# Layer-normalised selective state-space scan plus top-two expert mixture with residual

A Trainium2 kernel in raw Bass, and a series of changes to it. Each change is traced through the code, then its result is given.

The sequence is cut into 8 chunks of 512 rows, and every engine runs its own `main(c)` of 16 slots per chunk, with a hardware loop that takes two chunks per turn in the middle of the run. While chunk `c` goes through its 16-state scan, the same slots prepare chunk `c + 1`: normalisation, routing, the projections and the softplus. TensorE places its front jobs in three rotating PSUM banks through `bank_for`, which waits until the previous job on the bank has been read. Sync moves rows through DRAM, Pool and the Vector engine share the products, ACT makes the decays, and the Vector engine scans. Only semaphores order the engines, and `Chunk.count` turns a chunk's place in the run into the value to wait for.

## The inputs

The reference program's inputs, by name, type and shape:

~~~text
L0_attn_x: float32 [2, 2048, 128]
L0_attn_W_in: float32 [128, 512]
L0_attn_b_in: float32 [512]
L0_attn_W_x: float32 [256, 32]
L0_attn_b_x: float32 [32]
L0_attn_W_dt: float32 [256, 256]
L0_attn_b_dt: float32 [256]
L0_attn_W_out: float32 [256, 128]
L0_attn_b_out: float32 [128]
L0_attn_A_log: float32 [256, 16]
L0_attn_D_param: float32 [256]
L0_ffn_router_w: float32 [128, 8]
L0_ffn_router_b: float32 [8]
L0_ffn_routed_w1: float32 [8, 128, 64]
L0_ffn_routed_w3: float32 [8, 128, 64]
L0_ffn_routed_w2: float32 [8, 64, 128]
L0_ffn_shared_w1: float32 [2, 128, 64]
L0_ffn_shared_w3: float32 [2, 128, 64]
L0_ffn_shared_w2: float32 [2, 64, 128]
~~~

## The kernel

This version passes the check below. Parts that the changes do not touch are left out, as marked.

~~~python
import concourse.bass as bass
from concourse import mybir
from contextlib import ExitStack
F32 = mybir.dt.float32
BF16 = mybir.dt.bfloat16
U32 = mybir.dt.uint32
ALU = mybir.AluOpType
ACT = mybir.ActivationFunctionType
EXP_LN_SET = "natural_log_exp_and_others"
P = 128
BATCH, SEQ, D = 2, 2048, 128
INNER, STATES = 256, 16
KD = INNER // P
EXPERTS, SHARED, H = 8, 2, 64
EPT = P // H
RT = EXPERTS // EPT
ET = (EXPERTS + SHARED) // EPT
CHUNK = 512
NT = CHUNK // P
CHUNKS = BATCH * SEQ // CHUNK
CPB = SEQ // CHUNK
PARTS = 3
BC = 2 * STATES
SPREAD = PARTS * (BC + EXPERTS)
EPS = 1e-5
BIG = 3.4028234e38
POOL_B = [1, 3, 5, 7, 10, 12, 14]
DVE_B = [s for s in range(STATES) if s not in POOL_B]
POOL_B_LAST = [5, 11]
DVE_C_LAST = [STATES - 3, STATES - 1]
C_RING, Y_RING, B_RING, BX_DVE_RING, BX_POOL_RING, H_RING = 4, 4, 2, 3, 2, 8
assert 2 * len(POOL_B) % BX_POOL_RING == 0 and 2 * len(DVE_B) % BX_DVE_RING == 0
assert 2 * len(POOL_B) % B_RING == 0
N_FIRST, N_WEIGHTS, N_SMALL = 3, 13 + PARTS, 4
ACT_STEPS, DVE_STEPS = 2 * 4, 2 * 2
SLOT = {"T0": 6, "R0": 7, "Z0": 8, "Z1": 8, "Z2": 9, "Z3": 9, "O0": 10, "A0": 10, "X0": 11, "D0": 12, "D1": 13,
        "O1": 15, "O2": 16, "O3": 16, "A1": 17, "A2": 17, "A3": 18, "A4": 18, "M0": 19, "M1": 19,
        "G0": 20, "M2": 20, "G1": 21, "G2": 21, "M3": 21, "G3": 22, "M4": 22}
JOBS = list(SLOT)
JOB_BANKS = 3
JOBS[1:1] = ["--", "--"]
JOBS.insert(JOBS.index("D1") + 1, "--")
assert len(JOBS) % JOB_BANKS == 0
BANK = {job: i % JOB_BANKS for i, job in enumerate(JOBS)}
LOAD_B, SPREAD_B, BX, DECAY, SCAN, LOAD_C, TIMES_C, SUM = 0, 0, -1, -3, -4, -4, -6, -8
STATS, RSTD, NORM, FINISH_Y, TOP2, DIFF, RATIO, TOTAL, GATES, SILU_XZ = 2, 2, 4, 7, 8, 8, 9, 10, 10, 10
SAVE_BC, REST_1, PART_2, REST_2, DTU, SILU_UP = 13, 13, 14, 15, (14, 15), 19
LOAD_X, LOAD_RESIDUAL, SEND = 8, 7, 5
class Chunk:
    def __init__(self, k, turn=None):
        self.k, self.turn, self.parity = k, turn, k % 2
    def __add__(self, d):
        return Chunk(self.k + d, self.turn)
    def count(self, per, more):
        v = per * self.k + more
        return v if self.turn is None else self.turn * (2 * per) + v
    @property
    def index(self):
        return self.count(1, 0)
    def since(self, k):
        return self.turn is not None or self.k >= k
    @property
    def last(self):
        return self.turn is None and self.k == CHUNKS - 1
    @property
    def pool_b(self):
        return POOL_B_LAST if self.last else POOL_B
    @property
    def dve_b(self):
        return [s for s in range(STATES) if s not in self.pool_b]
    @property
    def dve_c(self):
        return DVE_C_LAST if self.last else []
    def pool_c_before(self, s):
        return len([i for i in range(s) if i not in self.dve_c])
    @property
    def first(self):
        return self.turn is None and self.k == 0
    @property
    def real(self):
        return self.turn is not None or 0 <= self.k < CHUNKS
def ring_slot(c, per, k, ring):
    return (per * c.k + k) % ring
def ring_fills(c, per, k, ring):
    fills = (per * c.k + k) // ring + 1
    return fills if c.turn is None else c.turn * (2 * per // ring) + fills
class Steps:
    def __init__(self):
        self.n, self.turn, self.per = 0, None, 0
    def next(self):
        self.n += 1
        return self.n if self.turn is None else self.turn * self.per + self.n
    def enter(self, turn, per):
        self.turn, self.per, self.base = turn, per, self.n
    def leave(self, turns):
        assert self.n - self.base == self.per, (self.n - self.base, self.per)
        self.n, self.turn = self.base + turns * self.per, None
# ... lines 98 to 110 left out
def job_lives(n, job):
    return n.turn is not None or (0 <= n.k - 2 < CHUNKS - 1 if job[0] == "O" else n.real)
def at_state(c, slot, ahead):
    return c + (slot + ahead) // STATES, (slot + ahead) % STATES
def mixed_layer_program(nc, x, W_in, b_in, W_x, b_x, W_dt, b_dt, W_out, b_out, A_log, D_param,
# ... lines 116 to 120 left out
    with ctx:
        def sb(name, shape, dt=F32):
            return ctx.enter_context(nc.sbuf_tensor(name, shape, dt))
        def pb(name, shape):
            return ctx.enter_context(nc.psum_tensor(name, shape, F32))
        def sem(name):
            return ctx.enter_context(nc.semaphore(name))
# ... lines 128 to 168 left out
        diff = sb("diff", [P, NT])
        ratio = sb("ratio", [P, NT])
        total = sb("total", [P, NT])
        gate = sb("gate", [P, NT, 2])
        pick = sb("pick", [P, NT, 2, EXPERTS])
        gates3 = sb("gates3", [P, NT, PARTS, EXPERTS])
        xz = sb("xz", [P, 2, 2 * KD, CHUNK])
        up = sb("up", [P, ET, CHUNK])
        hid = sb("hid", [P, 2, ET, CHUNK])
        bc_sb = sb("bc_sb", [BC, CHUNK])
        part = sb("part", [SPREAD, CHUNK], BF16)
        parts = sb("parts", [SPREAD, 2, CHUNK], BF16)
        soft = sb("soft", [P, KD, CHUNK])
        dt = sb("dt", [P, 2, KD, CHUNK])
        dtu = sb("dtu", [P, 2, KD, CHUNK])
        yz = sb("yz", [P, KD, CHUNK])
        out_sb = sb("out_sb", [P, NT, D])
        carry = sb("carry", [P, KD, STATES])
        h_ring = sb("h_ring", [P, KD, H_RING, CHUNK])
# ... lines 188 to 224 left out
        s_pick = sem("picks_weighted")
        s_gates = sem("gates_ready")
        s_Z = sem("in_proj_done")
        s_xz = sem("in_proj_read")
        s_A = sem("w1_done")
        s_up = sem("w1_read")
        s_silu = sem("silu_done")
        s_upsilu = sem("up_silu_done")
        s_X = sem("x_dbl_done")
        s_biased = sem("x_dbl_biased")
        s_xdbl = sem("bc_copied")
        s_p1 = sem("part1_ready")
        s_r1 = sem("rest1_ready")
        s_p2 = sem("part2_ready")
        s_parts = sem("parts_ready")
        s_D = sem("dt_proj_done")
        s_soft = sem("softplus_ready")
        s_dt = sem("dt_ready")
        s_dtu = sem("dtu_ready")
        s_M = sem("w3_done")
        s_hid = sem("hid_ungated")
        s_gated = sem("hid_gated")
        s_Bps = sem("b_spread")
        s_Gps = sem("gate_spread")
        s_saved = sem("bc_saved")
        s_Bsb = [sem(f"b_loaded_{i}") for i in range(B_RING)]
# ... lines 251 to 266 left out
        block = ctx.enter_context(nc.Block())
        def whole_run(eng, main, steps=None, per=0, first=1, last=CHUNKS - 2):
            chunks = [Chunk(k) for k in range(-1, CHUNKS + 1)]
            pairs = (last - first + 1) // 2
            for c in chunks[:first + 1]:
                main(c)
            with eng.Fori(0, pairs) as turn:
                if steps:
                    steps.enter(turn, per)
                main(Chunk(first, turn))
                main(Chunk(first + 1, turn))
                if steps:
                    steps.leave(pairs)
            for c in chunks[last + 2:]:
                main(c)
        @block.sync
        def _(sp):
            def load_x(c):
                if c.since(2):
                    sp.wait_ge(s_xn, c.count(1, -1))
                sp.dma_start(x_t[:, c.parity], x_v[c.index]).then_inc(s_x[c.parity], 16)
            def load_residual(c):
                if c.since(1):
                    sp.wait_ge(s_sent, c.count(16, 0))
                sp.dma_start(x_res[:], x_v[c.index]).then_inc(s_res, 16)
            def send(c):
                sp.wait_ge(s_out, c.count(NT, NT))
                sp.dma_start(out_v[c.index], out_sb[:]).then_inc(s_sent, 16)
            def save_bc(n):
                sp.wait_ge(s_xdbl, n.count(1, 1))
                sp.dma_start(bc_rows[n.parity], bc_sb[:]).then_inc(s_saved, 16)
            def load_b(c, s):
                k = c.pool_b.index(s)
                if k == 0 and c.turn is None:
                    sp.wait_ge(s_saved, c.count(16, 16))
                if k >= B_RING or c.since(1):
                    sp.wait_ge(s_bxp, c.count(len(POOL_B), k + 1 - B_RING))
                i = ring_slot(c, len(POOL_B), k, B_RING)
                sp.dma_start(b_sb[:, i], bc_rows[c.parity, s:s + 1, :].to_broadcast([P, CHUNK])
                             ).then_inc(s_Bsb[i], 16)
            def load_c(c, s):
                if s >= C_RING or c.since(1):
                    sp.wait_ge(s_hc, c.count(STATES, s + 1 - C_RING))
                sp.dma_start(c_sb[:, s % C_RING],
                             bc_rows[c.parity, STATES + s:STATES + s + 1, :].to_broadcast([P, CHUNK])
                             ).then_inc(s_Csb[s % C_RING], 16)
            def main(c):
                n = c + 1
                for slot in range(STATES):
                    d, s = at_state(c, slot, LOAD_C)
                    if d.real:
                        load_c(d, s)
                    d, s = at_state(c, slot, LOAD_B)
                    if d.real and s in d.pool_b:
                        load_b(d, s)
                    if slot == SEND and (c + -2).real:
                        send(c + -2)
                    if slot == SAVE_BC and n.real:
                        save_bc(n)
                    if slot == LOAD_X and (n + 1).real and (n + 1).since(2):
                        load_x(n + 1)
                    if slot == LOAD_RESIDUAL and (c + -1).real:
                        load_residual(c + -1)
            load_x(Chunk(0))
            sp.dma_start(ident[:], ident_c).then_inc(s_ident, 16)
            for dst, src in [
                (w_r[:], router_w), (w_in[:], W_in), (iota[:], iota_c),
            ]:
                sp.dma_start(dst, src).then_inc(s_first, 16)
            for dst, src in [
                (w1[:, 0:EXPERTS, :], routed_w1.rearrange("e d h -> d e h")),
# ... lines 338 to 348 left out
            ]:
                sp.dma_start(dst, src).then_inc(s_weights, 16)
            load_x(Chunk(1))
            whole_run(sp, main, first=2, last=CHUNKS - 3)
            send(Chunk(CHUNKS - 1))
            sp.wait_ge(s_sent, 16 * CHUNKS)
            sp.wait_ge(s_saved, 16 * CHUNKS)
        @block.gpsimd
        def _(pool):
            def inverse_deviation(n):
                pool.wait_ge(s_stats, n.count(1, 1))
                pool.tensor_tensor(minus_mean[:], mean_var[:, :, 0], minus_one[:], ALU.mult)
                pool.tensor_tensor(var_eps[:], mean_var[:, :, 1], eps[:], ALU.add).then_inc(s_vareps, 1)
                pool.wait_ge(s_vareps, n.count(1, 1))
                pool.tensor_tensor(rstd[:], var_eps[:], minus_half[:], ALU.pow).then_inc(s_rstd, 1)
                pool.wait_ge(s_rstd, n.count(1, 1))
                pool.tensor_tensor(shift[:], minus_mean[:], rstd[:], ALU.mult).then_inc(s_shift, 1)
            def wide(ap):
                return ap.unsqueeze(3).to_broadcast([P, NT, 2, EXPERTS])
            def second_less_first(n):
                pool.wait_ge(s_top, n.count(1, 1))
                pool.tensor_tensor(diff[:], top[:, :, 1], top[:, :, 0], ALU.subtract).then_inc(s_diff, 1)
                pool.tensor_copy(top_f[:], top_at[:, :, 0:2]).then_inc(s_diff, 1)
            def gates(n):
                pool.wait_ge(s_gate1, n.count(1, 1))
                pool.tensor_tensor(gate[:, :, 1], ratio[:], gate[:, :, 0], ALU.mult).then_inc(s_gate2, 1)
                pool.wait_ge(s_gate2, n.count(1, 1))
                pool.tensor_tensor(pick[:], pick[:], wide(gate[:]), ALU.mult).then_inc(s_pick, 1)
                pool.wait_ge(s_pick, n.count(1, 1))
                for q in range(PARTS):
                    ins = pool.tensor_tensor(gates3[:, :, q], pick[:, :, 0], pick[:, :, 1], ALU.add)
                ins.then_inc(s_gates, 1)
            def make_selectors():
                pool.wait_ge(s_weights, 16 * N_WEIGHTS)
                pool.tensor_copy(selector[:, 0:STATES], rows[:, 0:STATES].unsqueeze(2).to_broadcast([SPREAD, STATES, P])
                                 ).then_inc(s_selector, 1)
                pool.tensor_copy(selector[:, STATES:].rearrange("r j (e h) -> r (j e) h", e=EPT),
                                 rows[:, STATES:].unsqueeze(2).to_broadcast([SPREAD, EXPERTS, H])).then_inc(s_selector, 1)
            def dt_times_u(n, k):
                pool.wait_ge(s_dt, n.count(KD, k + 1))
                pool.tensor_tensor(dtu[:, n.parity, k], dt[:, n.parity, k], xz[:, n.parity, k],
                                   ALU.mult).then_inc(s_dtu, 1)
# ... lines 391 to 404 left out
            def h_times_c(c, s):
                loads = STATES // C_RING
                pool.wait_ge(s_Csb[s % C_RING], c.count(16 * loads, 16 * (s // C_RING + 1)))
                pool.wait_ge(s_scan, c.count(KD * STATES, KD * (s + 1)))
                if s >= Y_RING or c.since(1):
                    pool.wait_ge(s_sum, c.count(STATES, s + 1 - Y_RING))
                pool.tensor_tensor(hc[:, s % Y_RING], h_ring[:, :, s % H_RING],
                                   c_sb[:, s % C_RING].unsqueeze(1).to_broadcast([P, KD, CHUNK]),
                                   ALU.mult).then_inc(s_hc, 1)
            def main(c):
                for slot in range(STATES):
                    n = c + 1
                    d, s = at_state(c, slot, BX)
                    if d.real and s in d.pool_b:
                        bx(d, s)
                    if slot == RSTD and n.real:
                        inverse_deviation(n)
                    if slot == DIFF and n.real:
                        second_less_first(n)
                    if slot == GATES and n.real:
                        gates(n)
                        if n.first:
                            make_selectors()
                    if slot in DTU and n.real:
                        dt_times_u(n, DTU.index(slot))
                    d, s = at_state(c, slot, TIMES_C)
                    if d.real and s not in d.dve_c:
                        h_times_c(d, s)
# ... lines 433 to 441 left out
        def _(act):
            steps = Steps()
            def normalise(n):
                act.wait_ge(s_shift, n.count(1, 1))
                for t in range(NT):
                    ins = nc.scalar.activation(xn[:, t], x_t[:, n.parity, t], ACT.Identity,
                                               scale=rstd[:, t:t + 1], bias=shift[:, t:t + 1])
                ins.then_inc(s_xn, 1)
            def transposed_rows(n):
                act.wait_ge(s_T, n.count(1, 1))
                nc.scalar.copy(xn_t[:], job_ps[BANK["T0"]][:]).then_inc(s_xnT, 1)
            def decay_rates():
                act.wait_ge(s_small, 16 * N_SMALL)
                nc.scalar.activation(a_neg[:], a_log[:], ACT.Exp).then_inc(s_a, 1)
                act.wait_ge(s_a, 1)
                nc.scalar.activation(a_neg[:], a_neg[:], ACT.Copy, scale=-1.0).then_inc(s_a, 1)
            def input_projection(n, m):
                if m == 0 and n.since(2):
                    act.wait_ge(s_yz, n.count(1, -1))
                if m == 0 and n.first:
                    decay_rates()
                act.wait_ge(s_Z, n.count(2 * KD, m + 1))
                nc.scalar.activation(xz[:, n.parity, m], job_ps[BANK[f"Z{m}"]][:], ACT.Identity,
                                     bias=bias_in[:, m:m + 1]).then_inc(s_xz, 1)
            def expert_up(n, j):
                act.wait_ge(s_A, n.count(ET, j + 1))
                nc.scalar.copy(up[:, j], job_ps[BANK[f"A{j}"]][:]).then_inc(s_up, 1)
            def first_part(n):
                ps = job_ps[BANK["X0"]][0:SPREAD, :]
                if n.first:
                    act.wait_ge(s_biasx, 16 * PARTS)
                    act.wait_ge(s_nobias, 1)
                act.wait_ge(s_X, n.count(1, 1))
                nc.scalar.activation(ps, ps, ACT.Identity, bias=bias_x3[:, 0:1]).then_inc(s_biased, 1)
                act.wait_ge(s_biased, n.count(1, 1))
                nc.scalar.copy(bc_sb[:], ps[0:BC, :]).then_inc(s_xdbl, 1)
                nc.scalar.copy(part[:], ps).then_inc(s_p1, 1)
            def second_part(n):
                act.wait_ge(s_r1, n.count(1, 1))
                nc.scalar.copy(part[:], job_ps[BANK["X0"]][0:SPREAD, :]).then_inc(s_p2, 1)
            def softplus_begin(n, k):
                ps = job_ps[BANK[f"D{k}"]]
                act.wait_ge(s_D, n.count(KD, k + 1))
                nc.scalar.activation(soft[:, k], ps[:], ACT.Abs, bias=bias_dt[:, k:k + 1]).then_inc(s_act, 1)
                nc.scalar.activation(ps[:], ps[:], ACT.Relu, bias=bias_dt[:, k:k + 1])
            def softplus_end(n, k):
                act.wait_ge(s_act, steps.next())
                nc.scalar.activation(soft[:, k], soft[:, k], ACT.Exp, scale=-1.0).then_inc(s_act, 1)
                act.wait_ge(s_act, steps.next())
                nc.scalar.activation(soft[:, k], soft[:, k], ACT.Ln, bias=1.0).then_inc(s_soft, 1)
            def silu_xz(n):
                act.wait_ge(s_xz, n.count(2 * KD, 2 * KD))
                u, z = xz[:, n.parity, 0:KD], xz[:, n.parity, KD:]
                nc.scalar.activation(u, u, ACT.Silu).then_inc(s_silu, 1)
                nc.scalar.activation(z, z, ACT.Silu).then_inc(s_silu, 1)
                nc.scalar.preload_act_table_set(EXP_LN_SET)
            def silu_up(n):
                act.wait_ge(s_up, n.count(ET, ET))
                nc.scalar.activation(up[:], up[:], ACT.Silu).then_inc(s_upsilu, 1)
                nc.scalar.preload_act_table_set(EXP_LN_SET)
            def gate_ratio(n):
                act.wait_ge(s_diff, n.count(2, 2))
                nc.scalar.activation(ratio[:], diff[:], ACT.Exp).then_inc(s_ratio, 1)
                act.wait_ge(s_ratio, n.count(1, 1))
                nc.scalar.activation(total[:], ratio[:], ACT.Identity, bias=1.0).then_inc(s_total, 1)
            def decay(c, s):
                if s == 0 and c.first:
                    act.wait_ge(s_a, 2)
                for k in range(KD):
                    if s == 0:
                        act.wait_ge(s_dt, c.count(KD, k + 1))
                    if s > 0 or c.since(1):
                        act.wait_ge(s_scan, c.count(KD * STATES, KD * (s - 1) + k + 1))
                    nc.scalar.activation(decay_ps[:, k], dt[:, c.parity, k], ACT.Exp,
                                         scale=a_neg[:, k, s:s + 1]).then_inc(s_decay, 1)
# ... lines 517 to 532 left out
            def main(c):
                n = c + 1
                for slot in range(STATES):
                    d, s = at_state(c, slot, DECAY)
                    if d.real:
                        decay(d, s)
                    if c.real:
                        evacuate(c, slot + STATES)
                        if slot + STATES == SILU_UP:
                            silu_up(c)
                    if n.real and slot == PART_2:
                        second_part(n)
                    if n.real:
                        evacuate(n, slot)
                        if slot == NORM:
                            normalise(n)
                        if slot == RATIO:
                            gate_ratio(n)
                        if slot == SILU_XZ:
                            silu_xz(n)
# ... lines 553 to 563 left out
        def _(dve):
            V = nc.vector
            steps = Steps()
            def every_tile(ap):
                return ap.unsqueeze(1).to_broadcast([P, NT, EXPERTS])
            def norm_stats(n):
                loaded = 16 * (n.k // 2 + 1)
                dve.wait_ge(s_x[n.parity], loaded if n.turn is None else n.turn * 16 + loaded)
                for t in range(NT):
                    ins = V.bn_stats(stats[:, t], x_t[:, n.parity, t])
                ins.then_inc(s_dve, 1)
                dve.wait_ge(s_dve, steps.next())
                V.memset(seat[:], 0.0)
                for t in range(NT):
                    ins = V.bn_aggr(mean_var[:, t], stats[:, t])
                ins.then_inc(s_stats, 1)
            def route_top(n):
# ... lines 581 to 584 left out
                V.tensor_tensor(logits[:], job_ps[BANK["R0"]][:, 0:NT * EXPERTS].rearrange("p (t e) -> p t e", t=NT),
                                every_tile(bias_r[:]), ALU.add).then_inc(s_logits, 1)
                dve.wait_ge(s_logits, n.count(1, 1))
                V.memset(seat[:], 0.0)
                for t in range(NT):
                    ins = V.max(top[:, t], logits[:, t])
                ins.then_inc(s_dve, 1)
                dve.wait_ge(s_dve, steps.next())
                V.memset(seat[:], 0.0)
                for t in range(NT):
                    ins = V.max_index(top_at[:, t], top[:, t], logits[:, t])
                ins.then_inc(s_top, 1)
            def first_gate(n):
                dve.wait_ge(s_total, n.count(1, 1))
                V.tensor_tensor(pick[:], iota[:].unsqueeze(1).unsqueeze(1).to_broadcast([P, NT, 2, EXPERTS]),
                                top_f[:].unsqueeze(3).to_broadcast([P, NT, 2, EXPERTS]), ALU.is_equal)
                V.reciprocal(gate[:, :, 0], total[:]).then_inc(s_gate1, 1)
            def take_part_1(n):
                ps = job_ps[BANK["X0"]][0:SPREAD, :]
                if n.first:
                    dve.wait_ge(s_weights, 16 * N_WEIGHTS)
                dve.wait_ge(s_saved, n.count(16, 16))
                dve.wait_ge(s_p1, n.count(1, 1))
                V.scalar_tensor_tensor(ps, part[:], part_mask[:, 0:1], ps, ALU.mult, ALU.add).then_inc(s_r1, 1)
            def take_part_2(n):
                dve.wait_ge(s_p2, n.count(1, 1))
                V.scalar_tensor_tensor(parts[:, n.parity], part[:], part_mask[:, 1:2], job_ps[BANK["X0"]][0:SPREAD, :],
                                       ALU.mult, ALU.add).then_inc(s_parts, 1)
            def softplus_sum(n, k):
                dve.wait_ge(s_soft, n.count(KD, k + 1))
                V.tensor_tensor(dt[:, n.parity, k], job_ps[BANK[f"D{k}"]][:], soft[:, k], ALU.add).then_inc(s_dt, 1)
            def hidden(n, j):
                if j == 0:
                    dve.wait_ge(s_upsilu, n.count(1, 1))
                dve.wait_ge(s_M, n.count(ET, j + 1))
                V.tensor_tensor(hid[:, n.parity, j], job_ps[BANK[f"M{j}"]][:], up[:, j], ALU.mult).then_inc(s_hid, 1)
            def gated(n, j):
                dve.wait_ge(s_Gps, n.count(RT, j + 1))
                dve.wait_ge(s_hid, n.count(ET, j + 1))
                V.tensor_tensor(hid[:, n.parity, j], job_ps[BANK[f"G{j}"]][:], hid[:, n.parity, j],
                                ALU.mult).then_inc(s_gated, 1)
            def bx(c, s):
                k = c.dve_b.index(s)
                if k == 0:
                    dve.wait_ge(s_dtu, c.count(KD, KD))
                dve.wait_ge(s_Bps, c.count(len(DVE_B), k + 1))
                before = (c.dve_b if k >= BX_DVE_RING else DVE_B)[k - BX_DVE_RING]
                if k >= BX_DVE_RING:
                    dve.wait_ge(s_scan, c.count(KD * STATES, KD * (before + 1)))
                elif c.since(1):
                    dve.wait_ge(s_scan, c.count(KD * STATES, KD * (before + 1 - STATES)))
                V.tensor_tensor(bx_dve[:, ring_slot(c, len(DVE_B), k, BX_DVE_RING)], b_ps[:].unsqueeze(1).to_broadcast([P, KD, CHUNK]),
                                dtu[:, c.parity], ALU.mult).then_inc(s_bxd, 1)
            def scan(c, s):
                if s in c.pool_b:
                    k = c.pool_b.index(s)
                    bx_s = bx_pool[:, ring_slot(c, len(POOL_B), k, BX_POOL_RING)]
                    dve.wait_ge(s_bxp, c.count(len(POOL_B), k + 1))
                else:
                    k = c.dve_b.index(s)
                    bx_s = bx_dve[:, ring_slot(c, len(DVE_B), k, BX_DVE_RING)]
                    dve.wait_ge(s_bxd, c.count(len(DVE_B), k + 1))
                if s % H_RING == 0:
                    extra = 0 if c.turn is None and c.k == CHUNKS - 1 else s // H_RING
# ... lines 649 to 651 left out
                for d in range(KD):
                    dve.wait_ge(s_decay, c.count(KD * STATES, KD * s + d + 1))
                    V.tensor_tensor_scan(h_ring[:, d, s % H_RING], decay_ps[:, d], bx_s[:, d],
                                         carry[:, d, s:s + 1], ALU.mult, ALU.add).then_inc(s_scan, 1)
            def keep_carry(c, s):
                dve.wait_ge(s_scan, c.count(KD * STATES, KD * (s + 1)))
                following = (c + 1).index
                V.tensor_scalar(carry[:, :, s + 1 - H_RING:s + 1], h_ring[:, :, :, CHUNK - 1],
                                keep[:, 0, bass.ds(following, 1)], keep[:, 1, bass.ds(following, 1)],
                                ALU.max, ALU.min).then_inc(s_carry, 1)
            def h_times_c(c, s):
                loads = STATES // C_RING
                dve.wait_ge(s_Csb[s % C_RING], c.count(16 * loads, 16 * (s // C_RING + 1)))
                dve.wait_ge(s_scan, c.count(KD * STATES, KD * (s + 1)))
                dve.wait_ge(s_sum, c.count(STATES, s + 1 - Y_RING))
                V.tensor_tensor(hc[:, s % Y_RING], h_ring[:, :, s % H_RING],
                                c_sb[:, s % C_RING].unsqueeze(1).to_broadcast([P, KD, CHUNK]),
                                ALU.mult).then_inc(s_hc_dve, 1)
            def finish_y(c):
                dve.wait_ge(s_sum, c.count(STATES, STATES))
                for k in range(KD):
                    V.scalar_tensor_tensor(y_ps[:, k], xz[:, c.parity, k], d_par[:, k:k + 1], y_ps[:, k],
                                           ALU.mult, ALU.add).then_inc(s_skip, 1)
                dve.wait_ge(s_skip, c.count(KD, KD))
                V.tensor_tensor(yz[:], y_ps[:], xz[:, c.parity, KD:], ALU.mult).then_inc(s_yz, 1)
            def add_residual(c, t):
                dve.wait_ge(s_O, c.count(NT, t + 1))
                if t == 0:
                    dve.wait_ge(s_res, c.count(16, 16))
                ps = last_ps[t] if c.last else job_ps[BANK[f"O{t}"]]
                V.tensor_tensor(out_sb[:, t], ps[:, 0:D], x_res[:, t], ALU.add).then_inc(s_out, 1)
            def front(n, slot):
                if slot == STATS:
                    norm_stats(n)
                if slot == TOP2:
                    route_top(n)
                if slot == TOTAL:
                    first_gate(n)
                if slot == REST_1:
                    take_part_1(n)
                if slot == REST_2:
                    take_part_2(n)
                for job, k in [(job, int(job[1])) for job in JOBS if SLOT.get(job) == slot - 1]:
                    if job[0] == "M":
                        hidden(n, k)
                    if job[0] == "G":
                        gated(n, k)
                for k in range(KD):
                    if slot == SLOT[f"D{k}"] + 2:
                        softplus_sum(n, k)
            def main(c):
                n = c + 1
                for slot in range(STATES):
                    d, s = at_state(c, slot, SCAN)
                    if d.real:
                        scan(d, s)
                        if (s + 1) % H_RING == 0 and (d + 1).real:
                            keep_carry(d, s)
                    d, s = at_state(c, slot, BX)
                    if d.real and s in d.dve_b:
                        bx(d, s)
                    d, s = at_state(c, slot, TIMES_C)
                    if d.real and s in d.dve_c:
                        h_times_c(d, s)
                    if c.real:
                        front(c, slot + STATES)
                    if n.real:
                        front(n, slot)
                    if slot == FINISH_Y and (c + -1).real:
                        finish_y(c + -1)
                    for t in range(NT):
                        for m, at in ((c + -1, slot), (c + -2, slot + STATES)):
                            if at == SLOT[f"O{t}"] + 1 and m.real and not m.last:
                                add_residual(m, t)
            V.memset(bias_x3[PARTS * BC:SPREAD, :], 0.0).then_inc(s_nobias, 1)
            V.memset(ones[:], 1.0)
            V.memset(carry[:], 0.0).then_inc(s_carry, 1)
            whole_run(dve, main, steps, DVE_STEPS, first=2, last=CHUNKS - 3)
            for t in range(NT):
                add_residual(Chunk(CHUNKS - 1), t)
        @block.tensor
        def _(pe):
            mm = nc.tensor.matmul
            def bank_for(n, job):
                found = job_before(n, job)
                if found:
                    m, before = found
                    kind, j = before[0], int(before[1])
                    if kind == "T":
                        pe.wait_ge(s_xnT, m.count(1, 1))
                    elif kind == "R":
                        pe.wait_ge(s_logits, m.count(1, 1))
                    elif kind == "Z":
                        pe.wait_ge(s_xz, m.count(2 * KD, j + 1))
                    elif kind == "A":
                        pe.wait_ge(s_up, m.count(ET, j + 1))
                    elif kind == "O":
                        pe.wait_ge(s_out, m.count(NT, j + 1 - 2 * NT))
                    elif kind == "X":
                        pe.wait_ge(s_parts, m.count(1, 1))
                    elif kind == "D":
                        pe.wait_ge(s_dt, m.count(KD, j + 1))
                    elif kind == "M":
                        pe.wait_ge(s_hid, m.count(ET, j + 1))
                    elif kind == "G":
                        pe.wait_ge(s_gated, m.count(RT, j + 1))
                return job_ps[BANK[job]]
            def project_experts(c, t, ps):
                if t == 0:
                    pe.wait_ge(s_gated, c.count(RT, RT))
                    pe.wait_ge(s_hid, c.count(ET, ET))
                mm(ps, ones[:], bias_out[:], start=True, stop=False)
                for j in range(ET):
                    mm(ps, hid[:, c.parity, j, t * P:(t + 1) * P], w2[:, j], start=False, stop=False)
            def project_scan(c, t, ps):
                if t == 0:
                    pe.wait_ge(s_yz, c.count(1, 1))
                for k in range(KD):
                    ins = mm(ps, yz[:, k, t * P:(t + 1) * P], w_out[:, k], start=False, stop=(k == KD - 1))
                ins.then_inc(s_O, 1)
            def front_job(n, job):
                ps = bank_for(n, job)
                u = xz[:, n.parity]
                kind, j = job[0], int(job[1])
                if kind == "T" and n.first:
                    pe.wait_ge(s_ident, 16)
                if kind == "R" and n.first:
                    pe.wait_ge(s_first, 16 * N_FIRST)
                if kind == "A" and j == 0 and n.first:
                    pe.wait_ge(s_weights, 16 * N_WEIGHTS)
                if kind == "T":
                    pe.wait_ge(s_xn, n.count(1, 1))
                    for t in range(NT):
                        ins = nc.tensor.transpose(ps[:, t * P:(t + 1) * P], xn[:, t], ident[:])
                    ins.then_inc(s_T, 1)
                if kind == "R":
                    pe.wait_ge(s_xnT, n.count(1, 1))
                    for t in range(NT):
                        ins = mm(ps[:, t * EXPERTS:(t + 1) * EXPERTS], xn_t[:, t * P:(t + 1) * P], w_r[:],
                                 start=True, stop=True)
                    ins.then_inc(s_R, 1)
                if kind == "Z":
                    mm(ps[:], w_in[:, j * P:(j + 1) * P], xn_t[:], start=True, stop=True).then_inc(s_Z, 1)
                if kind == "A":
                    mm(ps[:], w1[:, EPT * j:EPT * (j + 1)], xn_t[:], start=True, stop=True).then_inc(s_A, 1)
                if kind == "O":
                    project_experts(n + -2, j, ps[:, 0:D])
                    project_scan(n + -2, j, ps[:, 0:D])
                if kind == "X":
                    pe.wait_ge(s_silu, n.count(2, 1))
                    pe.wait_ge(s_gates, n.count(1, 1))
                    for k in range(KD):
                        mm(ps[0:PARTS * BC, :], w_x3[:, k], u[:, k], start=(k == 0), stop=(k == KD - 1))
# ... lines 805 to 812 left out
                if kind == "M":
                    mm(ps[:], w3[:, EPT * j:EPT * (j + 1)], xn_t[:], start=True, stop=True).then_inc(s_M, 1)
                if kind == "G":
                    pe.wait_ge(s_parts, n.count(1, 1))
                    mm(ps[:], selector[:, STATES + j], parts[:, n.parity], start=True, stop=True).then_inc(s_Gps, 1)
            def spread_b(c, s):
                k = c.dve_b.index(s)
                if k == 0 and c.first:
                    pe.wait_ge(s_selector, 2)
                if k == 0:
                    pe.wait_ge(s_parts, c.count(1, 1))
                if k > 0 or c.since(1):
                    pe.wait_ge(s_bxd, c.count(len(DVE_B), k))
                mm(b_ps[:], selector[:, s], parts[:, c.parity], start=True, stop=True).then_inc(s_Bps, 1)
            def sum_states(c, s):
                if s in c.dve_c:
                    pe.wait_ge(s_hc_dve, c.dve_c.index(s) + 1)
                else:
                    pe.wait_ge(s_hc, c.count(STATES, c.pool_c_before(s) + 1))
                if s == 0 and c.since(1):
                    pe.wait_ge(s_yz, c.count(1, 0))
                for d in range(KD):
                    ins = mm(y_ps[:, d], ident[:], hc[:, s % Y_RING, d], start=(s == 0), stop=(s == STATES - 1))
                ins.then_inc(s_sum, 1)
            def jobs(n, slot):
                for job in JOBS:
                    if SLOT.get(job) == slot and job_lives(n, job):
                        front_job(n, job)
            def last_output(slot):
                c = Chunk(CHUNKS - 1)
                if slot == 0:
                    pe.wait_ge(s_bxd, c.count(len(DVE_B), len(c.dve_b)))
                    pe.wait_ge(s_out, c.count(NT, 0))
                for t in range(NT):
                    if slot == 0:
                        project_experts(c, t, last_ps[t][:, 0:D])
                    if slot == FINISH_Y:
                        project_scan(c, t, last_ps[t][:, 0:D])
            def main(c):
                for slot in range(STATES):
                    if c.k == CHUNKS:
                        last_output(slot - 1)
                    d, s = at_state(c, slot, SUM)
                    if d.real and s > 0:
                        sum_states(d, s)
                    e, i = at_state(c, slot, SPREAD_B)
                    if e.real and i in e.dve_b and not e.last:
                        spread_b(e, i)
                    jobs(c, slot + STATES)
                    jobs(c + 1, slot)
                    if d.real and s == 0:
                        sum_states(d, s)
                    if e.real and i in e.dve_b and e.last:
                        spread_b(e, i)
            whole_run(pe, main, first=2, last=CHUNKS - 3)
_INS = ["L0_attn_x", "L0_attn_W_in", "L0_attn_b_in", "L0_attn_W_x", "L0_attn_b_x", "L0_attn_W_dt", "L0_attn_b_dt",
        "L0_attn_W_out", "L0_attn_b_out", "L0_attn_A_log", "L0_attn_D_param", "L0_ffn_router_w", "L0_ffn_router_b",
        "L0_ffn_routed_w1", "L0_ffn_routed_w3", "L0_ffn_routed_w2", "L0_ffn_shared_w1", "L0_ffn_shared_w3",
        "L0_ffn_shared_w2"]
def _constants(np):
    rows = np.zeros((SPREAD, STATES + EXPERTS), np.float32)
    mask = np.zeros((SPREAD, 2), np.float32)
# ... lines 875 to 886 left out
    iota = np.tile(np.arange(EXPERTS, dtype=np.float32), (P, 1))
    return [("ident", np.eye(P, dtype=np.float32)), ("rows", rows), ("part_mask", mask), ("iota", iota),
            ("keep", keep)]
def kernel(**inputs):
# ... lines 891 to 898 left out
    for name, a in list(data.items()) + _constants(_np):
        a = _np.ascontiguousarray(a)
        arrays[f"in_{name}_dram"] = a
        args.append(nc.dram_tensor(f"in_{name}_dram", a.shape, mybir.dt.from_np(a.dtype), kind="ExternalInput").ap())
    args.append(nc.dram_tensor("bc_rows", (2, BC, CHUNK), F32, kind="Internal").ap())
    args.append(nc.dram_tensor("out_dram", (BATCH, SEQ, D), F32, kind="ExternalOutput").ap())
# ... lines 905 to 908 left out
~~~

## The check

Each version is built for the chip and then run in the instruction-level simulator with its race detector on. The run must end, and the outputs must be finite and agree with the reference within bounds. A version can fail by a data race (a PSUM bank conflict among them), a semaphore race, a deadlock, NaN or inf, wrong values, a read of memory that it has not written, or a refusal by the build. The simulator fills memory that was never written with NaN and refuses most reads of bytes that still belong to an earlier tile.

## Change 1, to the kernel above

~~~diff
--- before.py
+++ after.py
@@ -33,14 +33,13 @@
 assert 2 * len(POOL_B) % B_RING == 0
 N_FIRST, N_WEIGHTS, N_SMALL = 3, 13 + PARTS, 4
 ACT_STEPS, DVE_STEPS = 2 * 4, 2 * 2
-SLOT = {"T0": 6, "R0": 7, "Z0": 8, "Z1": 8, "Z2": 9, "Z3": 9, "O0": 10, "A0": 10, "X0": 11, "D0": 12, "D1": 13,
-        "O1": 15, "O2": 16, "O3": 16, "A1": 17, "A2": 17, "A3": 18, "A4": 18, "M0": 19, "M1": 19,
+SLOT = {"T0": 6, "R0": 7, "Z0": 8, "Z1": 8, "Z2": 9, "Z3": 9, "O0": 10, "X0": 11, "D0": 12, "D1": 13,
+        "O1": 14, "O2": 15, "O3": 16, "A0": 17, "A1": 17, "A2": 18, "A3": 18, "A4": 18, "M0": 19, "M1": 19,
         "G0": 20, "M2": 20, "G1": 21, "G2": 21, "M3": 21, "G3": 22, "M4": 22}
 JOBS = list(SLOT)
 JOB_BANKS = 3
-JOBS[1:1] = ["--", "--"]
-JOBS.insert(JOBS.index("D1") + 1, "--")
-assert len(JOBS) % JOB_BANKS == 0
+while len(JOBS) % JOB_BANKS:
+    JOBS.append("--")
 BANK = {job: i % JOB_BANKS for i, job in enumerate(JOBS)}
 LOAD_B, SPREAD_B, BX, DECAY, SCAN, LOAD_C, TIMES_C, SUM = 0, 0, -1, -3, -4, -4, -6, -8
 STATS, RSTD, NORM, FINISH_Y, TOP2, DIFF, RATIO, TOTAL, GATES, SILU_XZ = 2, 2, 4, 7, 8, 8, 9, 10, 10, 10
@@ -175,7 +174,7 @@
         xz = sb("xz", [P, 2, 2 * KD, CHUNK])
         up = sb("up", [P, ET, CHUNK])
         hid = sb("hid", [P, 2, ET, CHUNK])
-        bc_sb = sb("bc_sb", [BC, CHUNK])
+        rest = sb("rest", [SPREAD, CHUNK])
         part = sb("part", [SPREAD, CHUNK], BF16)
         parts = sb("parts", [SPREAD, 2, CHUNK], BF16)
         soft = sb("soft", [P, KD, CHUNK])
@@ -231,13 +230,13 @@
         s_silu = sem("silu_done")
         s_upsilu = sem("up_silu_done")
         s_X = sem("x_dbl_done")
-        s_biased = sem("x_dbl_biased")
-        s_xdbl = sem("bc_copied")
+        s_xdbl = sem("x_dbl_read")
         s_p1 = sem("part1_ready")
         s_r1 = sem("rest1_ready")
         s_p2 = sem("part2_ready")
         s_parts = sem("parts_ready")
         s_D = sem("dt_proj_done")
+        s_relu = sem("dt_proj_read")
         s_soft = sem("softplus_ready")
         s_dt = sem("dt_ready")
         s_dtu = sem("dtu_ready")
@@ -294,7 +293,7 @@
                 sp.dma_start(out_v[c.index], out_sb[:]).then_inc(s_sent, 16)
             def save_bc(n):
                 sp.wait_ge(s_xdbl, n.count(1, 1))
-                sp.dma_start(bc_rows[n.parity], bc_sb[:]).then_inc(s_saved, 16)
+                sp.dma_start(bc_rows[n.parity], rest[0:BC, :]).then_inc(s_saved, 16)
             def load_b(c, s):
                 k = c.pool_b.index(s)
                 if k == 0 and c.turn is None:
@@ -467,23 +466,22 @@
                 act.wait_ge(s_A, n.count(ET, j + 1))
                 nc.scalar.copy(up[:, j], job_ps[BANK[f"A{j}"]][:]).then_inc(s_up, 1)
             def first_part(n):
-                ps = job_ps[BANK["X0"]][0:SPREAD, :]
                 if n.first:
                     act.wait_ge(s_biasx, 16 * PARTS)
                     act.wait_ge(s_nobias, 1)
                 act.wait_ge(s_X, n.count(1, 1))
-                nc.scalar.activation(ps, ps, ACT.Identity, bias=bias_x3[:, 0:1]).then_inc(s_biased, 1)
-                act.wait_ge(s_biased, n.count(1, 1))
-                nc.scalar.copy(bc_sb[:], ps[0:BC, :]).then_inc(s_xdbl, 1)
-                nc.scalar.copy(part[:], ps).then_inc(s_p1, 1)
+                nc.scalar.activation(rest[:], job_ps[BANK["X0"]][0:SPREAD, :], ACT.Identity,
+                                     bias=bias_x3[:, 0:1]).then_inc(s_xdbl, 1)
+                act.wait_ge(s_xdbl, n.count(1, 1))
+                nc.scalar.copy(part[:], rest[:]).then_inc(s_p1, 1)
             def second_part(n):
                 act.wait_ge(s_r1, n.count(1, 1))
-                nc.scalar.copy(part[:], job_ps[BANK["X0"]][0:SPREAD, :]).then_inc(s_p2, 1)
+                nc.scalar.copy(part[:], rest[:]).then_inc(s_p2, 1)
             def softplus_begin(n, k):
                 ps = job_ps[BANK[f"D{k}"]]
                 act.wait_ge(s_D, n.count(KD, k + 1))
                 nc.scalar.activation(soft[:, k], ps[:], ACT.Abs, bias=bias_dt[:, k:k + 1]).then_inc(s_act, 1)
-                nc.scalar.activation(ps[:], ps[:], ACT.Relu, bias=bias_dt[:, k:k + 1])
+                nc.scalar.activation(dt[:, n.parity, k], ps[:], ACT.Relu, bias=bias_dt[:, k:k + 1]).then_inc(s_relu, 1)
             def softplus_end(n, k):
                 act.wait_ge(s_act, steps.next())
                 nc.scalar.activation(soft[:, k], soft[:, k], ACT.Exp, scale=-1.0).then_inc(s_act, 1)
@@ -600,19 +598,18 @@
                                 top_f[:].unsqueeze(3).to_broadcast([P, NT, 2, EXPERTS]), ALU.is_equal)
                 V.reciprocal(gate[:, :, 0], total[:]).then_inc(s_gate1, 1)
             def take_part_1(n):
-                ps = job_ps[BANK["X0"]][0:SPREAD, :]
                 if n.first:
                     dve.wait_ge(s_weights, 16 * N_WEIGHTS)
                 dve.wait_ge(s_saved, n.count(16, 16))
                 dve.wait_ge(s_p1, n.count(1, 1))
-                V.scalar_tensor_tensor(ps, part[:], part_mask[:, 0:1], ps, ALU.mult, ALU.add).then_inc(s_r1, 1)
+                V.scalar_tensor_tensor(rest[:], part[:], part_mask[:, 0:1], rest[:], ALU.mult, ALU.add).then_inc(s_r1, 1)
             def take_part_2(n):
                 dve.wait_ge(s_p2, n.count(1, 1))
-                V.scalar_tensor_tensor(parts[:, n.parity], part[:], part_mask[:, 1:2], job_ps[BANK["X0"]][0:SPREAD, :],
+                V.scalar_tensor_tensor(parts[:, n.parity], part[:], part_mask[:, 1:2], rest[:],
                                        ALU.mult, ALU.add).then_inc(s_parts, 1)
             def softplus_sum(n, k):
                 dve.wait_ge(s_soft, n.count(KD, k + 1))
-                V.tensor_tensor(dt[:, n.parity, k], job_ps[BANK[f"D{k}"]][:], soft[:, k], ALU.add).then_inc(s_dt, 1)
+                V.tensor_tensor(dt[:, n.parity, k], dt[:, n.parity, k], soft[:, k], ALU.add).then_inc(s_dt, 1)
             def hidden(n, j):
                 if j == 0:
                     dve.wait_ge(s_upsilu, n.count(1, 1))
@@ -748,9 +745,9 @@
                     elif kind == "O":
                         pe.wait_ge(s_out, m.count(NT, j + 1 - 2 * NT))
                     elif kind == "X":
-                        pe.wait_ge(s_parts, m.count(1, 1))
+                        pe.wait_ge(s_xdbl, m.count(1, 1))
                     elif kind == "D":
-                        pe.wait_ge(s_dt, m.count(KD, j + 1))
+                        pe.wait_ge(s_relu, m.count(KD, j + 1))
                     elif kind == "M":
                         pe.wait_ge(s_hid, m.count(ET, j + 1))
                     elif kind == "G":
@@ -777,7 +774,7 @@
                     pe.wait_ge(s_ident, 16)
                 if kind == "R" and n.first:
                     pe.wait_ge(s_first, 16 * N_FIRST)
-                if kind == "A" and j == 0 and n.first:
+                if kind == "X" and n.first:
                     pe.wait_ge(s_weights, 16 * N_WEIGHTS)
                 if kind == "T":
                     pe.wait_ge(s_xn, n.count(1, 1))
~~~

The change moves the `x_dbl` parts from PSUM to a new SBUF buffer `rest`, writes the Relu into `dt`, frees the X and D banks on `s_xdbl` and `s_relu`, and reorders `SLOT`. Two things are to be checked: whether `first_part` overwrites `rest` only after the previous chunk's `save_bc` and `take_part_2` have read it, and whether `dt` has no pending reader when `softplus_begin` writes it.

`first_part(n)` writes `rest` behind `act.wait_ge(s_X, n.count(1, 1))`, the count for PE's X job at slot 11 of `main(n-1)`. At slot 0 of that pass PE ran `spread_b` for state 0 of chunk n-1, which waits for that chunk's `s_parts`. `take_part_2` raises `s_parts` after `s_p2`; `second_part` raises `s_p2` after `s_r1`; `take_part_1` raises `s_r1` only after `s_saved` reached `n.count(16, 16)`. The Trainium skill's TensorE page has matmuls start and complete in program order, so both reads of the old `rest` precede `s_X`.

Chunk n shares its half of `dt` with chunk n-2, whose readers are `softplus_sum`, which raises `s_dt`, and `dt_times_u` and `decay`, which wait for it. The D jobs stand at slots 12 and 13 of `main(n-1)`. At slot 7 PE waits in `sum_states` for `s_hc` of state 15 of n-2. That `h_times_c` waited for all 32 scans; each scan waited for its `s_decay`, and state 0's scan for `s_bxd`, whose `bx` waited for both `s_dtu`. Every old read is therefore finished before `s_D` lets `softplus_begin` write.

Verdict: it passes the check.

Result: the version passed the check.

## Change 2, on top of change 1

~~~diff
--- before.py
+++ after.py
@@ -717,9 +717,8 @@
                     if slot == FINISH_Y and (c + -1).real:
                         finish_y(c + -1)
                     for t in range(NT):
-                        for m, at in ((c + -1, slot), (c + -2, slot + STATES)):
-                            if at == SLOT[f"O{t}"] + 1 and m.real and not m.last:
-                                add_residual(m, t)
+                        if slot == SLOT[f"O{t}"] + 1 and (c + -1).real:
+                            add_residual(c + -1, t)
             V.memset(bias_x3[PARTS * BC:SPREAD, :], 0.0).then_inc(s_nobias, 1)
             V.memset(ones[:], 1.0)
             V.memset(carry[:], 0.0).then_inc(s_carry, 1)
~~~

The change reduces the `add_residual` calls in the Vector engine's `main` to one test of `slot` against `SLOT[f"O{t}"] + 1`, always for chunk `c + -1`. Two things are to be checked: whether the last chunk's `add_residual` is emitted exactly once for each `t`, and whether every `O` job's slot plus one is a value that `slot` takes in `range(STATES)`.

In `main(Chunk(8))`, `(c + -1).real` holds for chunk 7, so slots 11 and 15 emit `add_residual` for `t` 0 and 1. The loop behind `whole_run` then emits all four, so two are emitted twice. That lies at the end of the program; the other place stops the run sooner.

The `O` slots are 10, 14, 15 and 16, so the test needs `slot` to be 11, 15, 16 and 17, while `range(STATES)` ends at 15. `t` 2 and 3 are never emitted from `main`, and a chunk raises `s_out` by 2 where 4 are counted.

After `main(Chunk(1))`, `s_out` is 2. `O2` and `A1` are entries 11 and 14 of `JOBS`, both bank 2. At slot 1 of the next pass PE reaches chunk 2's `A1`, and `bank_for` waits for 8 + 3 - 8 = 3. The Vector engine's next `add_residual` stands at slot 11. At slot 3 its `bx` for state 2 waits for `s_Bps` at 18 + 2 = 20. PE has raised 19, and the `spread_b` for state 2 is at slot 2, behind `A1`. Each engine waits for the other.

Verdict: it deadlocks.

Result: the version deadlocked.

~~~text
DeadlockException: Deadlock detected!
simulate(): machine quiescent with 11 timeline(s) still parked — deadlock:
  Core 0: DVE waits for PE, PE waits for DVE.
  The program has branches, so an instruction said to be still to come may never run.
  Core 0: DVE is stuck at I-2374 (EventSemaphore, just before kernel.py:633): b_spread (Sem149) is 19 and must be >= 20. PE I-3803 (Matmult, kernel.py:822) adds 1 on each pass of its loop, and PE is stuck in that loop at I-3831; 40 more instructions would add to it.
  Core 0: PE is stuck at I-3831 (Matmult, kernel.py:792): out_added (Sem169) is 2 and must be >= 3. DVE I-2594 (TensorTensor, kernel.py:679) would add 1, but comes 106 instructions after I-2374, where DVE is stuck; 13 more instructions would add to it.
[cut]
~~~

## Change 3, on top of change 1

This one passes the check and is taken as given; later changes start from it.

~~~diff
--- before.py
+++ after.py
@@ -33,18 +33,18 @@
 assert 2 * len(POOL_B) % B_RING == 0
 N_FIRST, N_WEIGHTS, N_SMALL = 3, 13 + PARTS, 4
 ACT_STEPS, DVE_STEPS = 2 * 4, 2 * 2
-SLOT = {"T0": 6, "R0": 7, "Z0": 8, "Z1": 8, "Z2": 9, "Z3": 9, "O0": 10, "X0": 11, "D0": 12, "D1": 13,
-        "O1": 14, "O2": 15, "O3": 16, "A0": 17, "A1": 17, "A2": 18, "A3": 18, "A4": 18, "M0": 19, "M1": 19,
+SLOT = {"T0": 6, "R0": 7, "Z0": 8, "Z1": 8, "Z2": 9, "Z3": 9, "O0": 10, "A0": 10, "X0": 11, "D0": 12, "O1": 12,
+        "D1": 13, "A1": 13, "O2": 14, "O3": 14, "A2": 15, "A3": 16, "A4": 17, "M0": 19, "M1": 19,
         "G0": 20, "M2": 20, "G1": 21, "G2": 21, "M3": 21, "G3": 22, "M4": 22}
 JOBS = list(SLOT)
 JOB_BANKS = 3
 while len(JOBS) % JOB_BANKS:
     JOBS.append("--")
 BANK = {job: i % JOB_BANKS for i, job in enumerate(JOBS)}
-LOAD_B, SPREAD_B, BX, DECAY, SCAN, LOAD_C, TIMES_C, SUM = 0, 0, -1, -3, -4, -4, -6, -8
+LOAD_B, SPREAD_B, BX, DECAY, SCAN, LOAD_C, TIMES_C, SUM = 1, 0, -1, -3, -4, -4, -6, -8
 STATS, RSTD, NORM, FINISH_Y, TOP2, DIFF, RATIO, TOTAL, GATES, SILU_XZ = 2, 2, 4, 7, 8, 8, 9, 10, 10, 10
 SAVE_BC, REST_1, PART_2, REST_2, DTU, SILU_UP = 13, 13, 14, 15, (14, 15), 19
-LOAD_X, LOAD_RESIDUAL, SEND = 8, 7, 5
+LOAD_X, LOAD_RESIDUAL, SEND, SEND_LAST = 7, 5, 0, 4
 class Chunk:
     def __init__(self, k, turn=None):
         self.k, self.turn, self.parity = k, turn, k % 2
@@ -312,14 +312,14 @@
             def main(c):
                 n = c + 1
                 for slot in range(STATES):
+                    if slot == (SEND if c.k < CHUNKS else SEND_LAST) and (c + -2).real:
+                        send(c + -2)
+                    d, s = at_state(c, slot, LOAD_B)
+                    if d.real and s in d.pool_b:
+                        load_b(d, s)
                     d, s = at_state(c, slot, LOAD_C)
                     if d.real:
                         load_c(d, s)
-                    d, s = at_state(c, slot, LOAD_B)
-                    if d.real and s in d.pool_b:
-                        load_b(d, s)
-                    if slot == SEND and (c + -2).real:
-                        send(c + -2)
                     if slot == SAVE_BC and n.real:
                         save_bc(n)
                     if slot == LOAD_X and (n + 1).real and (n + 1).since(2):
@@ -675,7 +675,8 @@
                 dve.wait_ge(s_O, c.count(NT, t + 1))
                 if t == 0:
                     dve.wait_ge(s_res, c.count(16, 16))
-                ps = last_ps[t] if c.last else job_ps[BANK[f"O{t}"]]
+                last = c.turn is None and c.k == CHUNKS - 1
+                ps = last_ps[t] if last else job_ps[BANK[f"O{t}"]]
                 V.tensor_tensor(out_sb[:, t], ps[:, 0:D], x_res[:, t], ALU.add).then_inc(s_out, 1)
             def front(n, slot):
                 if slot == STATS:
@@ -717,15 +718,12 @@
                     if slot == FINISH_Y and (c + -1).real:
                         finish_y(c + -1)
                     for t in range(NT):
-                        for m, at in ((c + -1, slot), (c + -2, slot + STATES)):
-                            if at == SLOT[f"O{t}"] + 1 and m.real and not m.last:
-                                add_residual(m, t)
+                        if slot == SLOT[f"O{t}"] + 1 and (c + -1).real:
+                            add_residual(c + -1, t)
             V.memset(bias_x3[PARTS * BC:SPREAD, :], 0.0).then_inc(s_nobias, 1)
             V.memset(ones[:], 1.0)
             V.memset(carry[:], 0.0).then_inc(s_carry, 1)
-            whole_run(dve, main, steps, DVE_STEPS, first=2, last=CHUNKS - 3)
-            for t in range(NT):
-                add_residual(Chunk(CHUNKS - 1), t)
+            whole_run(dve, main, steps, DVE_STEPS)
         @block.tensor
         def _(pe):
             mm = nc.tensor.matmul
@@ -774,7 +772,7 @@
                     pe.wait_ge(s_ident, 16)
                 if kind == "R" and n.first:
                     pe.wait_ge(s_first, 16 * N_FIRST)
-                if kind == "X" and n.first:
+                if kind == "A" and j == 0 and n.first:
                     pe.wait_ge(s_weights, 16 * N_WEIGHTS)
                 if kind == "T":
                     pe.wait_ge(s_xn, n.count(1, 1))
@@ -839,7 +837,6 @@
                 c = Chunk(CHUNKS - 1)
                 if slot == 0:
                     pe.wait_ge(s_bxd, c.count(len(DVE_B), len(c.dve_b)))
-                    pe.wait_ge(s_out, c.count(NT, 0))
                 for t in range(NT):
                     if slot == 0:
                         project_experts(c, t, last_ps[t][:, 0:D])
@@ -853,13 +850,14 @@
                     if d.real and s > 0:
                         sum_states(d, s)
                     e, i = at_state(c, slot, SPREAD_B)
-                    if e.real and i in e.dve_b and not e.last:
+                    last = e.turn is None and e.k == CHUNKS - 1
+                    if e.real and i in e.dve_b and not last:
                         spread_b(e, i)
                     jobs(c, slot + STATES)
                     jobs(c + 1, slot)
                     if d.real and s == 0:
                         sum_states(d, s)
-                    if e.real and i in e.dve_b and e.last:
+                    if e.real and i in e.dve_b and last:
                         spread_b(e, i)
             whole_run(pe, main, first=2, last=CHUNKS - 3)
 _INS = ["L0_attn_x", "L0_attn_W_in", "L0_attn_b_in", "L0_attn_W_x", "L0_attn_b_x", "L0_attn_W_dt", "L0_attn_b_dt",
~~~

## Change 4, on top of change 3

~~~diff
--- before.py
+++ after.py
@@ -317,9 +317,8 @@
                     d, s = at_state(c, slot, LOAD_B)
                     if d.real and s in d.pool_b:
                         load_b(d, s)
-                    d, s = at_state(c, slot, LOAD_C)
-                    if d.real:
-                        load_c(d, s)
+                    if slot == SEND and (c + -2).real:
+                        send(c + -2)
                     if slot == SAVE_BC and n.real:
                         save_bc(n)
                     if slot == LOAD_X and (n + 1).real and (n + 1).since(2):
@@ -675,8 +674,7 @@
                 dve.wait_ge(s_O, c.count(NT, t + 1))
                 if t == 0:
                     dve.wait_ge(s_res, c.count(16, 16))
-                last = c.turn is None and c.k == CHUNKS - 1
-                ps = last_ps[t] if last else job_ps[BANK[f"O{t}"]]
+                ps = last_ps[t] if c.last else job_ps[BANK[f"O{t}"]]
                 V.tensor_tensor(out_sb[:, t], ps[:, 0:D], x_res[:, t], ALU.add).then_inc(s_out, 1)
             def front(n, slot):
                 if slot == STATS:
@@ -837,6 +835,7 @@
                 c = Chunk(CHUNKS - 1)
                 if slot == 0:
                     pe.wait_ge(s_bxd, c.count(len(DVE_B), len(c.dve_b)))
+                    pe.wait_ge(s_out, c.count(NT, 0))
                 for t in range(NT):
                     if slot == 0:
                         project_experts(c, t, last_ps[t][:, 0:D])
~~~

The change puts a `send` under `slot == SEND` where the Sync `main` called `load_c`, uses `c.last` in `add_residual`, and adds an `s_out` wait to `last_output`. Two things are to be checked: whether `c_sb` is filled and `s_Csb` raised for every state that `h_times_c` awaits, and whether each chunk raises `s_sent` by the 16 that `load_residual` counts.

`load_c` holds the DMA into `c_sb` that ends in `.then_inc(s_Csb[s % C_RING], 16)`, and the diff removes its call from Sync's `main`. `s_Csb[0]` stays at 0. At slot 6 of `main(Chunk(0))` Pool enters `h_times_c` for state 0 and waits for 16 on it.

The rest stops behind Pool. PE at slot 8 issues `spread_b` for state 8, the fifth of chunk 0, then `sum_states` for state 0 waits for `s_hc` at 1, which the held Pool product would raise. The Vector engine's `bx` for state 9 waits for `s_Bps` at 6, and that `spread_b` is at PE's slot 9. ACT's `gate_ratio` for chunk 1 waits for `s_diff` at 4, which Pool raises at slot 8. Nothing can move.

`send` now stands twice in `main`, so from `main(Chunk(2))` a chunk raises `s_sent` by 32 where `load_residual` counts 16. Its wait for 16 could pass while the second copy still reads `out_sb`. That second fault lies two passes behind the stall, so the stall is met first.

Verdict: it deadlocks.

Result: the version deadlocked.

~~~text
DeadlockException: Deadlock detected!
simulate(): machine quiescent with 54 timeline(s) still parked — deadlock:
  core 0 I-1024: parked on SemWait { wait: SyncWait { sync_type: semaphore, id: 121, ant_name: Some("diff_ready"), wait_mode: sem_ge_imm, wait_value: Some(4), wait_reg: None }, receive_overhead_ns: 8 }
  core 0 I-1026: parked on DeviceAcquire { device: Engine { engine: Activation, component: WAIT_STAGE }, role: OTHER, parts: DeviceParts { mask: 65535, mode: 0 } }
  core 0 I-1028: parked on DeviceAcquire { device: Engine { engine: Activation, component: WAIT_STAGE }, role: OTHER, parts: DeviceParts { mask: 65535, mode: 0 } }
  core 0 I-1030: parked on DeviceAcquire { device: Engine { engine: Activation, component: WAIT_STAGE }, role: OTHER, parts: DeviceParts { mask: 65535, mode: 0 } }
[cut]
~~~
